# Gated cross-attention followed by a top-two mixture-of-experts feed-forward layer

A Trainium2 kernel in raw Bass, and a series of changes to it. Each change is traced through the code, then its result is given.

For each of 16 batch rows the kernel normalises the queries, scores them against K keys in PSUM, takes a masked softmax, transposes the probabilities in twelve chunks and multiplies them with the context rows in ctx_sb. The result is added to x_all, a router picks two experts per token, and the tokens are scattered into per-expert regions of DRAM. A second loop runs T tiles of 128 tokens through gate, up and down matmuls, and the two results per token are added back to x_all. The sync, gpsimd, scalar, vector and tensor engines each run their own stream, with small rings of SBUF slots and PSUM banks between them. Counted semaphores such as ctx_loaded, probsT_raw and probsT_done order the hand-overs between engines.

## The inputs

The reference program's inputs, by name, type and shape:

~~~text
x: float32 [16, 100, 128]
ctx_1024: float32 [16, 1444, 128]
mask_BxS2_fk0: float32 [16, 1444]
g_xattn: float32 [1]
g_ffn: float32 [1]
L0_xattn_w_input: float32 [1, 128]
L0_xattn_dot_scale: float32 [128]
L0_ffn_W_router: float32 [8, 128]
L0_ffn_W_gate: float32 [8, 512, 128]
L0_ffn_W_up: float32 [8, 512, 128]
L0_ffn_W_down: float32 [8, 128, 512]
~~~

## The kernel

This version passes the check below. Parts that the changes do not touch are left out, as marked.

~~~python
from contextlib import ExitStack
import concourse.bass as bass
from concourse import mybir
ALU = mybir.AluOpType
ACT = mybir.ActivationFunctionType
F32 = mybir.dt.float32
F32R = mybir.dt.float32r
I32 = mybir.dt.int32
U32 = mybir.dt.uint32
X = mybir.AxisListType.X
P = 128
CHUNKS = 12
GROUPS = 3
GROUP = CHUNKS // GROUPS
RING = 4
CTX_RING = 3
W_RING = 3
COL_RING = 3
YRING = 8
NEG = -1e30
LOWEST = -3.0e38
EPS = 1e-5
EULER = 2.718281828459045
def key_order(keys):
    rows = [P] * (CHUNKS - 1) + [keys - P * (CHUNKS - 1)]
    starts = [sum(rows[:c]) for c in range(CHUNKS)]
    return rows, starts
PARTS = [(b, b + 2) for b in range(0, 16, 2)]
EARLY_PART = 4
EARLY = 8
REGION = 1792
ROUNDED = {4: (0,), 5: (1,), 6: (2, 3), 7: (4,), 8: (5, 6), 9: (7,), 10: (8, 9), 11: (10,), 12: (11, 12), 13: (13,),
           14: (14, 15)}
TAIL_ROWS = 384
def build(nc, x, ctx, ctx_cols, mask, w_input, w_small, w_experts, out):
    Q, B, D = x.shape
    K = ctx.shape[1]
    E = w_small.shape[1] - 3
    W = w_experts.shape[1]
    F = W // 3 // E
    FC = F // P
    UP, DOWN = E * F, 2 * E * F
    WC, DC = DOWN // B, E * F // B
    rows, starts = key_order(K)
    BODY = P * (CHUNKS - 1)
    TAIL = K - BODY
    assert 0 < TAIL <= P
    group_start = [starts[g * GROUP] for g in range(GROUPS)] + [K]
    assert D == P and (GROUP + 1) * Q <= 512 and B % RING == 0 and F == 512
    TOKENS = B * Q
    LAST = len(PARTS) - 1
    SURE = PARTS[EARLY_PART][1] * Q
    T = (2 * TOKENS + E * (P - 1)) // P
    ROW = D + 2
    DUMMY = E * REGION
    LATE = T - EARLY
    LOOP, LOOP_END = 3 * RING, T - RING
    assert REGION >= TOKENS + P and REGION >= (TOKENS + P - 1) // P * P
    assert EARLY * P <= 2 * SURE - E * (P - 1) + P - 1 and PARTS[-1][1] == B
    CUTS = 4
    MAIN = Q // 16 * 16
    WIDE = (Q + 15) // 16 * 16
    PIECES = 3
    PIECE = mask.shape[1] // PIECES
    LOW = 64
    assert PIECE == 512 and K <= PIECES * PIECE and B * PIECES <= LOW
    SPREAD = TAIL_ROWS // P
    assert TAIL_ROWS >= (TOKENS - PARTS[-2][1] * Q) + P - 1 and PARTS[-2][1] * Q + TAIL_ROWS <= REGION
    CUT = B // CUTS
    QUARTER = E * F // 4
    assert [c for b in sorted(ROUNDED) for c in ROUNDED[b]] == list(range(B))
    assert (LOOP_END - LOOP) % YRING == 0 and T % YRING == 0 and EARLY < LOOP and EARLY <= YRING
    slots = nc.dram_tensor("slots", [DUMMY + P, ROW], F32).ap()
    results = nc.dram_tensor("results", [2 * TOKENS + YRING * P, D], F32).ap()
    with ExitStack() as stack:
        def sb(name, shape, dt=F32):
            return stack.enter_context(nc.sbuf_tensor(name, shape, dt))
        def sem(name):
            return stack.enter_context(nc.semaphore(name))
        psum = stack.enter_context(nc.psum_tensor("psum", [P, 8, 512], F32))
        scores_ps = psum[:, 0:3, :].rearrange("p a n -> p (a n)")
        ring_ps = [psum[:, 3 + g, :] for g in range(GROUPS)]
        router_ps = psum[:, 6, :]
        attn_ps = psum[:, 7, :]
        rank_ps = psum[:, 2, 424:512]
        last_rank_ps = psum[:, 6, 2 * P:512]
        gate_ps = [psum[:, 0, :], psum[:, 2, :]]
        up_ps = [psum[:, 1, :], psum[:, 3, :]]
        hidT_ps = psum[:, 4, :]
        rowT_ps = psum[:, 5, 0:P]
        y_ps = psum[:, 7, 0:D]
        identity = sb("identity", [P, P])
        x_all = sb("x_all", [Q, B, D])
        zeros = sb("zeros", [Q, K])
        small = sb("small", [P, 3 + E])
        ds_col, gates_in, wr_sb = small[:, 0:1], small[:, 1:3], small[:, 3:3 + E]
        wi_rows = sb("wi_rows", [Q, D])
        weighed = sb("weighed", [Q, D])
        input_dot = sb("input_dot", [Q, 2])
        above = sb("above", [Q, 2])
        tanh_g = sb("tanh_g", [P, 2])
        w_raw = sb("w_raw", [P, W_RING, WC])
        w_hi = sb("w_hi", [P, DOWN], F32R)
        w_lo = sb("w_lo", [P, DOWN], F32R)
        w_down = sb("w_down", [P, E * F])
        ctx_sb = sb("ctx_sb", [P, CTX_RING, CHUNKS, D])
        ctxT = sb("ctxT", [P, COL_RING, K])
        scores = sb("scores", [P, K])
        probs = sb("probs", [P, K])
        probsT = sb("probsT", [P, CHUNKS, Q])
        stats1 = sb("stats1", [Q, 2, 6])
        mv1 = sb("mv1", [Q, B, 2])
        back1 = sb("back1", [Q, B])
        var1 = sb("var1", [Q, B])
        rstd1 = sb("rstd1", [Q, B])
        xn = sb("xn", [Q, 2, D])
# ... lines 117 to 132 left out
        N = 2
        G = 2
# ... lines 135 to 185 left out
        y_sb = sb("y_sb", [P, YRING, D])
        ctx_flat = ctx_sb[0:Q, :, :, :].rearrange("p r c d -> p (r c d)")
        first_sb, second_sb = (ctx_flat[:, j * B * D:(j + 1) * B * D].rearrange("q (b d) -> q b d", d=D) for j in range(2))
        mask_rows = LOW + B * PIECES
        select = sb("select", [mask_rows, B * PIECES], F32R)
        mask_raw = w_lo[0:mask_rows, 0:PIECE].bitcast(F32)
        mask_split = sb("mask_split", [mask_rows, PIECE], F32R)
        first_rowT_ps = psum[:, 2, 0:P]
        silu = [probs[:, n * F:(n + 1) * F] for n in range(2)]
        hidden = [scores[:, n * F:(n + 1) * F] for n in range(2)]
        X_GROUPS = [(0, 2), (2, 4), (4, 8), (8, 12), (12, 16)]
# ... lines 197 to 201 left out
        mask_lo_done = sem("mask_lo_done")
        ctx_loaded = [sem(f"ctx_loaded{s}") for s in range(CTX_RING)]
        col_loaded = [sem(f"col_loaded{s}") for s in range(COL_RING)]
        wi_loaded = sem("wi_loaded")
        w_loaded = [sem(f"w_loaded{s}") for s in range(W_RING)]
# ... lines 207 to 275 left out
        y_raw = sem("y_raw")
        y_done = sem("y_done")
        y_stored = [sem(f"y_stored{s}") for s in range(YRING)]
        first_loaded = [sem(f"first_loaded{m}") for m in range(CUTS)]
        second_loaded = [sem(f"second_loaded{m}") for m in range(CUTS)]
        rest_loaded = [sem(f"rest_loaded{j}") for j in range(2)]
        first_added = sem("first_added")
        second_added = sem("second_added")
        out_stored = sem("out_stored")
        def wait(eng, semaphore, value):
            if not isinstance(value, int) or value > 0:
                eng.wait_ge(semaphore, value)
        def apart(eng):
            eng.nop(nofuse=True)
        def over_tiles(eng, step, after=None):
            for n in range(LOOP):
                step(0, n)
                if after:
                    after(n)
            with eng.Fori(0, (LOOP_END - LOOP) // YRING) as i:
                for k in range(LOOP, LOOP + YRING):
                    step(i, k)
            for n in range(LOOP_END, T + 2):
                step(0, n)
        def pairs(j, m):
            return results[j * TOKENS:(j + 1) * TOKENS, :].rearrange("(q b) d -> q b d", b=B)[0:MAIN, m * CUT:(m + 1) * CUT, :]
        def last_pairs(j):
            return results[j * TOKENS:(j + 1) * TOKENS, :].rearrange("(q b) d -> q b d", b=B)[MAIN:Q, :, :]
        block = stack.enter_context(nc.Block())
        @block.sync
        def _(sp):
            def load_x(g):
                b0, b1 = X_GROUPS[g]
                if g < 2:
                    sp.dma_start(x_all[:, b0:b1, :], x[:, b0:b1, :]).then_inc(x_loaded[g], 16)
                else:
                    sp.dma_start(x_all[0:MAIN, b0:b1, :], x[0:MAIN, b0:b1, :]).then_inc(x_loaded[g], 16)
                    sp.dma_start(x_all[MAIN:Q, b0:b1, :], x[MAIN:Q, b0:b1, :]).then_inc(x_loaded[g], 16)
            def load_ctx(b):
                s = b % CTX_RING
                sp.dma_start(ctx_sb[:, s, 0:CHUNKS - 1, :],
                             ctx[b, 0:BODY, :].rearrange("(p c) d -> p c d", c=CHUNKS - 1)).then_inc(ctx_loaded[s], 16)
                sp.dma_start(ctx_sb[0:TAIL, s, CHUNKS - 1, :], ctx[b, BODY:K, :]).then_inc(ctx_loaded[s], 16)
            def load_cols(b):
                sp.dma_start(ctxT[:, b % COL_RING, :], ctx_cols[b, :, 0:K]).then_inc(col_loaded[b % COL_RING], 16)
            def load_weights(b):
                wait(sp, w_lo_done, b - W_RING + 1)
                sp.dma_start(w_raw[:, b % W_RING, :], w_experts[:, b * WC:(b + 1) * WC]).then_inc(w_loaded[b % W_RING], 16)
            def load_down(m):
                at = m * QUARTER
                sp.dma_start(w_down[:, at:at + QUARTER], w_experts[:, DOWN + at:DOWN + at + QUARTER]).then_inc(down_loaded, 16)
            pieces = mask.rearrange("b (t n) -> (b t) n", n=PIECE)
            load_x(0)
            sp.dma_start(mask_raw[0:B * PIECES, :], pieces).then_inc(mask_loaded, 16)
            sp.dma_start(mask_raw[B * PIECES:LOW, :], pieces[0:LOW - B * PIECES, :]).then_inc(mask_loaded, 16)
            sp.dma_start(mask_raw[LOW:mask_rows, :], pieces).then_inc(mask_loaded, 16)
            load_cols(0)
            load_x(1)
            load_cols(1)
            load_ctx(0)
            load_x(2)
            load_cols(2)
            load_ctx(1)
            sp.wait_ge(scores_raw, 1)
            load_cols(COL_RING)
            load_ctx(2)
            load_x(3)
            for b in range(1, B - 2):
                if b + COL_RING < B:
                    sp.wait_ge(scores_raw, b + 1)
                    load_cols(b + COL_RING)
                sp.wait_ge(scores_done, b + 1)
                for c in ROUNDED.get(b + 1, ()):
# ... lines 349 to 367 left out
            def clear_tail(e):
                at = sp.value_load(tail_row[0:1, e:e + 1], min_val=0, max_val=DUMMY - TAIL_ROWS)
                sp.dma_start(slots[bass.ds(at, TAIL_ROWS), :].rearrange("(p r) d -> p r d", r=SPREAD),
                             empty[:, :, :]).then_inc(tails_stored, 16)
# ... lines 372 to 396 left out
        def _(pool):
            made = [0]
            def link(ins):
                made[0] += 1
                ins.then_inc(setup, 1)
                pool.wait_ge(setup, made[0])
            def root1(b0, b1):
                pool.wait_ge(mv1_done, b1)
                apart(pool)
                nc.gpsimd.tensor_scalar(var1[:, b0:b1], mv1[:, b0:b1, 1], EPS, None, ALU.add).then_inc(var1_done, b1 - b0)
                nc.gpsimd.tensor_scalar(back1[:, b0:b1], mv1[:, b0:b1, 0], -1.0, 0.0, ALU.mult, ALU.add).then_inc(back1_done, b1 - b0)
                pool.wait_ge(var1_done, b1)
                nc.gpsimd.tensor_tensor(rstd1[:, b0:b1], var1[:, b0:b1], power[:, 0:b1 - b0], ALU.pow).then_inc(rstd1_done, b1 - b0)
# ... lines 410 to 451 left out
            def normalise2(b):
                s = b % 2
                pool.wait_ge(rstd2_done, b + 1)
                pool.wait_ge(back2_done, b + 1)
                nc.gpsimd.tensor_scalar(pair_rows[:, b, :, 0:D], x_all[:, b, :].unsqueeze(1).to_broadcast([Q, 2, D]),
                                        back2[:, s:s + 1], rstd2[:, s:s + 1], ALU.add, ALU.mult).then_inc(xn2_done, 1)
            counted = [0]
            def chain(ins):
                counted[0] += 1
                ins.then_inc(gate_step, 1)
                pool.wait_ge(gate_step, counted[0])
# ... lines 463 to 483 left out
            def pair_landed(late):
                pool.wait_ge(scattered[late], sent[late])
            nc.gpsimd.memset(power[:, :], -0.5)
            link(nc.gpsimd.memset(identity[:, :], 0.0))
            nc.gpsimd.affine_select(out=identity[:, :], in_=identity[:, :], compare_op=ALU.not_equal, fill=1.0,
                                    base=0, pattern=[[-1, P]], channel_multiplier=1).then_inc(identity_done, 1)
            root1(0, 2)
# ... lines 491 to 525 left out
            def scatter_result(i, k):
# ... lines 527 to 529 left out
                pool.wait_ge(dest_done, n + 1)
                if k % 2 == 0 and k < LOOP_END:
                    wait(pool, y_stored[(k - 1) % YRING], i * 16 + 16 * ((k + YRING - 1) // YRING) if k else 0)
                apart(pool)
                nc.gpsimd.indirect_dma_start(results, bass.IndirectOffsetOnAxis(ap=dest[:, s:s + 1], axis=0),
# ... lines 535 to 543 left out
        def _(act):
            act.dma_start(small[:, :], w_small).then_inc(small_loaded, 16)
            act.dma_start(wi_rows[:, :], w_input.rearrange("o d -> (o d)").partition_broadcast(Q)).then_inc(wi_loaded, 16)
            def copy_qT(b):
                act.wait_ge(qT_raw, b + 1)
                nc.scalar.activation(qT[:, b % 2, :], ring_ps[0][:, GROUP * Q:GROUP * Q + Q],
                                     ACT.Identity, scale=ds_col).then_inc(qT_done, 1)
            def copy_probsT(b, g):
                act.wait_ge(probsT_raw, b * GROUPS + g + 1)
                n = rows[g * GROUP]
                nc.scalar.activation(probsT[0:n, g * GROUP:(g + 1) * GROUP, :],
                                     ring_ps[g][0:n, 0:GROUP * Q].rearrange("p (c q) -> p c q", c=GROUP),
                                     ACT.Copy).then_inc(probsT_done, 1)
            def copy_xn2T(b):
                act.wait_ge(xn2T_raw, b + 1)
                nc.scalar.activation(xn2T[:, :], router_ps[:, 0:Q], ACT.Copy).then_inc(xn2T_done, 1)
            def round_weights(b):
                act.wait_ge(w_loaded[b % W_RING], 16 * (b // W_RING + 1))
                apart(act)
                nc.scalar.activation(w_hi[:, b * WC:(b + 1) * WC], w_raw[:, b % W_RING, :], ACT.Copy).then_inc(w_hi_done, 1)
            def exp_gap(p):
                b0, b1 = PARTS[p]
                act.wait_ge(gap_done, p + 1)
                nc.scalar.activation(ratio[:, b0:b1], gap[:, b0:b1], ACT.Exp).then_inc(ratio_done, 1)
            def step(b):
                if b >= 1:
                    for g in range(GROUPS):
                        copy_probsT(b - 1, g)
                if 0 <= b - 2 < B - 3:
                    copy_xn2T(b - 2)
                if b + 1 < B:
                    copy_qT(b + 1)
                if b < B:
                    act.wait_ge(negmax_done, b + 1)
                    nc.scalar.activation(probs[0:Q, :], scores[0:Q, :], ACT.Exp, bias=negmax[:, b % 2:b % 2 + 1],
                                         accum_out=rowsum[:, b % RING:b % RING + 1]).then_inc(probs_done, 1)
                    if b == 0:
                        nc.scalar.activation(tanh_g[:, :], gates_in, ACT.Tanh).then_inc(tanh_done, 1)
                    if 4 <= b and b % 2 == 0:
                        exp_gap((b - 4) // 2)
                    for c in ROUNDED.get(b, ()):
                        round_weights(c)
# ... lines 586 to 592 left out
            def rowT_high(i, k, source=rowT_ps):
                n = i * YRING + k
                act.wait_ge(rowT_raw, n + 1)
                nc.scalar.activation(rowT_hi[:, k % 2, :], source, ACT.Copy).then_inc(rowT_hi_done, 1)
            def tile_step(i, k):
                n = i * YRING + k
                if 0 < k and k + 1 < T and k != EARLY - 1:
                    rowT_high(i, k + 1)
                if k == 2:
# ... lines 602 to 614 left out
                if k - 2 >= 0:
                    s = (k - 2) % YRING
                    act.wait_ge(y_raw, n - 1)
                    wait(act, y_stored[s], i * 16 + 16 * ((k - 2) // YRING))
                    nc.scalar.activation(y_sb[:, s, :], y_ps, ACT.Copy).then_inc(y_done, 1)
            rowT_high(0, 0, first_rowT_ps)
            copy_xn2T(B - 3)
            for g in range(GROUPS):
                copy_probsT(B - 1, g)
            exp_gap(LAST - 1)
# ... lines 625 to 639 left out
        def _(dve):
            def statistics1(b):
                s = b % 2
                for g, (b0, b1) in enumerate(X_GROUPS):
                    if b == b0:
                        dve.wait_ge(x_loaded[g], 16 if g < 2 else 32)
                nc.vector.bn_stats(stats1[:, s, :], x_all[:, b, :]).then_inc(stats1_done, 1)
                dve.wait_ge(stats1_done, b + 1)
                apart(dve)
                nc.vector.bn_aggr(mv1[:, b, :], stats1[:, s, :]).then_inc(mv1_done, 1)
            def weigh_input(b):
                s = b % 2
                dve.wait_ge(xn_done, b + 1)
                nc.vector.tensor_tensor_reduce(out=weighed[:, :], in0=xn[:, s, :], in1=wi_rows[:, :], scale=1.0, scalar=0.0,
                                               op0=ALU.mult, op1=ALU.add,
                                               accum_out=input_dot[:, s:s + 1]).then_inc(input_dot_done, 1)
            def attention_gain(b):
                dve.wait_ge(probs_done, b + 1)
                nc.vector.reciprocal(recip[:, :], rowsum[:, b % RING:b % RING + 1]).then_inc(recip_done, 1)
                dve.wait_ge(recip_done, b + 1)
                if b == 0:
                    dve.wait_ge(tanh_done, 1)
                nc.vector.tensor_scalar(gain[:, :], recip[:, :], tanh_g[0:Q, 0:1], None, ALU.mult).then_inc(gain_done, 1)
            def residual(b):
                dve.wait_ge(gain_done, b + 1)
                dve.wait_ge(attn_raw, b + 1)
                nc.vector.scalar_tensor_tensor(out=x_all[:, b, :], in0=attn_ps[0:Q, 0:D], scalar=gain[:, :],
                                               in1=x_all[:, b, :], op0=ALU.mult, op1=ALU.add).then_inc(x2_done, 1)
            def statistics2(b):
# ... lines 669 to 675 left out
            def split_weights(b):
                dve.wait_ge(w_hi_done, b + 1)
                apart(dve)
                nc.vector.tensor_tensor(w_lo[:, b * WC:(b + 1) * WC], w_raw[:, b % W_RING, :],
                                        w_hi[:, b * WC:(b + 1) * WC].bitcast(F32), ALU.subtract).then_inc(w_lo_done, 1)
            def masked_max(b):
# ... lines 682 to 684 left out
                apart(dve)
                nc.vector.tensor_tensor_reduce(out=scores[0:Q, :], in0=scores_ps[0:Q, 0:K], in1=zeros[:, :],
                                               scale=1.0, scalar=LOWEST, op0=ALU.add, op1=ALU.max,
                                               accum_out=rowmax[:, s]).then_inc(scores_done, 1)
# ... lines 689 to 694 left out
            def link(ins):
                linked[0] += 1
                ins.then_inc(route_step, 1)
                dve.wait_ge(route_step, linked[0])
            def top_two(b):
                m = b % 2
                values = router_ps[0:Q, P:P + E]
                dve.wait_ge(logits_raw, b + 1)
                if b == 0:
                    dve.wait_ge(tables_done, 1)
                link(nc.vector.max(top[:, m, :], values))
                nc.vector.max_index(top_i[:, m, :], top[:, m, :], values).then_inc(logits_done, 1)
            def choose(p):
                b0, b1 = PARTS[p]
                dve.wait_ge(logits_done, b1)
                link(nc.vector.tensor_tensor(choice[:, p % 2, :, :, :], expert_f[:, :, :, :],
                                             top_i[:, :, 0:2].unsqueeze(3).to_broadcast([Q, N, 2, E]), ALU.is_equal))
                nc.vector.tensor_tensor(gap[:, b0:b1], top[:, :, 1], top[:, :, 0], ALU.subtract).then_inc(gap_done, 1)
                link(nc.vector.tensor_tensor(chosen[:, p, 0:N, :], choice[:, p % 2, :, 0, :], choice[:, p % 2, :, 1, :], ALU.add))
                link(nc.vector.tensor_tensor(passed[:, b0 + 1, :], passed[:, b0, :], chosen[:, p, 0, :], ALU.add))
                nc.vector.tensor_tensor(passed[:, b1, :], passed[:, b0 + 1, :], chosen[:, p, 1, :], ALU.add).then_inc(passed_done, 1)
                dve.wait_ge(passed_done, p + 1)
            def gate_pair(p):
                b0, b1 = PARTS[p]
                dve.wait_ge(ratio_done, p + 1)
                nc.vector.tensor_scalar(gate_den[:, :], ratio[:, b0:b1], 1.0, None, ALU.add).then_inc(gate_den_done, 1)
                dve.wait_ge(gate_den_done, p + 1)
                nc.vector.reciprocal(gate_up1[:, :], gate_den[:, :]).then_inc(gate_inverse_done, 1)
                dve.wait_ge(gate_inverse_done, p + 1)
                nc.vector.tensor_scalar(pair_rows[:, b0:b1, 0, D], gate_up1[:, :], tanh_g[0:Q, 1:2], None, ALU.mult).then_inc(gate_first_done, 1)
                dve.wait_ge(gate_first_done, p + 1)
                nc.vector.tensor_tensor(pair_rows[:, b0:b1, 1, D], pair_rows[:, b0:b1, 0, D], ratio[:, b0:b1], ALU.mult).then_inc(gates_done, 1)
            def ranks_of(p):
                return (last_rank_ps if p >= LAST - 1 else rank_ps)[0:Q, 0:(N + 1) * E].rearrange("q (b e) -> q b e", e=E)
            def place(p):
                b0, b1 = PARTS[p]
# ... lines 731 to 741 left out
                dve.wait_ge(rank_done, p + 1)
                with nc.allow_low_precision(reason="row numbers are whole and written as integers"):
                    nc.vector.tensor_reduce(slot_i[:, b0:b1, :], slot[:, :, :, :], axis=X, op=ALU.add).then_inc(placed, 1)
                dve.wait_ge(placed, p + 1)
            def tile_counts(late):
                link(nc.vector.tensor_scalar(ntiles_i[:, :], count_i[:, :], 7, None, ALU.logical_shift_right))
                link(nc.vector.tensor_copy(ntiles[:, :], ntiles_i[:, :]))
                if late:
                    link(nc.vector.tensor_tensor(ntiles[:, :], ntiles[:, :], early_tiles[:, :], ALU.subtract))
                link(nc.vector.tensor_tensor(earlier[:, :, :], lower[:, :, :],
                                             ntiles[:, :].unsqueeze(1).to_broadcast([Q, E, E]), ALU.mult))
            def tile_runs(late):
                link(nc.vector.tensor_reduce(tile_start[:, :], earlier[:, :, :], axis=X, op=ALU.add))
                link(nc.vector.tensor_tensor(tile_end[:, :], tile_start[:, :], ntiles[:, :], ALU.add))
                if late:
                    link(nc.vector.tensor_tensor(tile_start[:, :], tile_start[:, :], early_tiles[:, :], ALU.subtract))
                else:
                    link(nc.vector.tensor_scalar(tile_start[:, :], tile_start[:, :], float(EARLY), None, ALU.min))
                    link(nc.vector.tensor_scalar(tile_end[:, :], tile_end[:, :], float(EARLY), None, ALU.min))
                    link(nc.vector.tensor_tensor(early_tiles[:, :], tile_end[:, :], tile_start[:, :], ALU.subtract))
                link(nc.vector.scalar_tensor_tensor(out=origin[:, 0:E], in0=tile_start[:, :], scalar=-float(P),
                                                    in1=region[:, 0:E], op0=ALU.mult, op1=ALU.add))
                link(nc.vector.tensor_tensor(jump[:, :], origin[:, 1:E + 1], origin[:, 0:E], ALU.subtract))
            def tile_rows(late):
                nt = LATE if late else EARLY
                t0 = EARLY if late else 0
                link(nc.vector.tensor_tensor(reached[:, 0:nt, :], tile_f[:, 0:nt, :],
                                             tile_end[:, :].unsqueeze(1).to_broadcast([Q, nt, E]), ALU.is_ge))
                link(nc.vector.tensor_tensor(moved[:, 0:nt, :], reached[:, 0:nt, :],
                                             jump[:, :].unsqueeze(1).to_broadcast([Q, nt, E]), ALU.mult))
                link(nc.vector.tensor_reduce(tile_move[:, 0:nt], moved[:, 0:nt, :], axis=X, op=ALU.add))
                link(nc.vector.scalar_tensor_tensor(out=tile_at[:, 0:nt], in0=tile_move[:, 0:nt], scalar=origin[:, 0:1],
                                                    in1=step_f[:, 0:nt], op0=ALU.add, op1=ALU.add))
                nc.vector.tensor_scalar(tile_row[:, t0:t0 + nt], tile_at[:, 0:nt], float(DUMMY), None,
                                        ALU.min).then_inc(late_ready if late else early_ready, 1)
            def tile_experts(late):
                nt = LATE if late else EARLY
                t0 = EARLY if late else 0
                link(nc.vector.tensor_reduce(tile_sum[:, 0:nt], reached[:, 0:nt, :], axis=X, op=ALU.add))
                nc.vector.tensor_scalar(tile_expert[:, t0:t0 + nt], tile_sum[:, 0:nt], float(E - 1), None,
                                        ALU.min).then_inc(experts_ready, 1)
            def step(b):
                if b >= 2:
                    residual(b - 2)
                    statistics2(b - 2)
                if b >= 1:
                    attention_gain(b - 1)
                split = ROUNDED.get(b - 1, ())
                for c in split[:1]:
                    split_weights(c)
                masked_max(b)
                if b + 1 < B:
                    weigh_input(b + 1)
                if 4 <= b and b % 2 == 0:
                    place((b - 4) // 2)
                if b == 1:
                    for t in range(4, 8):
                        statistics1(t)
                if 3 <= b and b + 5 < B:
                    statistics1(b + 5)
                if 2 <= b < B - 1:
                    top_two(b - 2)
                if 3 <= b < B - 1 and b % 2 == 1:
                    choose((b - 3) // 2)
                if b == 12:
                    tile_counts(False)
                    tile_runs(False)
                if b == 14:
                    tile_rows(False)
                    tile_experts(False)
                if 4 <= b and b % 2 == 0:
                    gate_pair((b - 4) // 2)
                for c in split[1:]:
                    split_weights(c)
            nc.vector.memset(zeros[:, :], 0.0)
            dve.wait_ge(identity_done, 1)
            nc.vector.tensor_tensor(select[:, :], identity[0:mask_rows, 0:B * PIECES], identity[0:mask_rows, LOW:mask_rows],
                                    ALU.add).then_inc(select_done, 1)
            statistics1(0)
            statistics1(1)
            dve.wait_ge(mask_hi_done, 1)
            apart(dve)
            nc.vector.scalar_tensor_tensor(out=mask_split[LOW:mask_rows, :], in0=mask_raw[LOW:mask_rows, :], scalar=NEG,
                                           in1=mask_split[LOW:mask_rows, :].bitcast(F32), op0=ALU.mult,
                                           op1=ALU.subtract).then_inc(mask_lo_done, 1)
            dve.wait_ge(wi_loaded, 16)
            weigh_input(0)
            statistics1(2)
            statistics1(3)
            for b in range(B):
                step(b)
            def rowT_low(i, k, source=rowT_ps):
                n = i * YRING + k
                dve.wait_ge(rowT_hi_done, n + 1)
                nc.vector.tensor_tensor(rowT_lo[:, k % 2, :], source, rowT_hi[:, k % 2, :].bitcast(F32),
                                        ALU.subtract).then_inc(rowT_lo_done, 1)
            def tile_step(i, k):
                n = i * YRING + k
                if 0 < k and k + 1 < T and k != EARLY - 1:
                    rowT_low(i, k + 1)
                if k < T:
# ... lines 843 to 862 left out
            def between(n):
                if n == 3:
                    tile_counts(True)
                if n == 4:
                    tile_runs(True)
                if n == 5:
                    tile_rows(True)
                if n == 6:
                    tile_experts(True)
            def add_first(m):
                part = x_all[:, m * CUT:(m + 1) * CUT, :]
                dve.wait_ge(first_loaded[m], 16)
                if m == 0:
                    dve.wait_ge(rest_loaded[0], 16)
                nc.vector.tensor_tensor(part, part, first_sb[:, m * CUT:(m + 1) * CUT, :], ALU.add).then_inc(first_added, 1)
            def add_second(m):
                part = x_all[:, m * CUT:(m + 1) * CUT, :]
                dve.wait_ge(second_loaded[m], 16)
                if m == 0:
                    dve.wait_ge(rest_loaded[1], 16)
                dve.wait_ge(first_added, m + 1)
                nc.vector.tensor_tensor(part, part, second_sb[:, m * CUT:(m + 1) * CUT, :], ALU.add).then_inc(second_added, 1)
            residual(B - 2)
            statistics2(B - 2)
            attention_gain(B - 1)
            rowT_low(0, 0, first_rowT_ps)
            top_two(B - 3)
            choose(LAST - 1)
            place(LAST - 1)
            gate_pair(LAST - 1)
            rowT_low(0, 1)
            over_tiles(dve, tile_step, between)
            dve.wait_ge(xn2_done, B)
            for m in range(CUTS):
                add_first(m)
            for m in range(CUTS):
                add_second(m)
        @block.tensor
        def _(pe):
            pe.wait_ge(identity_done, 1)
            def keep_warm(n):
                for _ in range(n):
                    nc.tensor.matmul(ring_ps[GROUPS - 1][:, (GROUP - 1) * Q:GROUP * Q], identity[:, :], identity[:, 0:Q], start=True, stop=True)
            def transpose_q(b):
                pe.wait_ge(xn_done, b + 1)
                nc.tensor.transpose(ring_ps[0][:, GROUP * Q:GROUP * Q + Q], xn[:, b % 2, :],
                                    identity[0:Q, 0:Q]).then_inc(qT_raw, 1)
            def add_mask(b):
                pe.wait_ge(select_done, 1)
                pe.wait_ge(mask_lo_done, 1)
                wait(pe, scores_done, b)
                wait(pe, rank_done, (b - 3) // 2)
                for t, n in enumerate(range(0, K, PIECE)):
                    m = min(PIECE, K - n)
                    nc.tensor.matmul(scores_ps[0:Q, n:n + m], select[:, b * PIECES + t:b * PIECES + t + 1].to_broadcast([mask_rows, Q]), mask_split[:, 0:m], start=True, stop=False)
            def score(b):
                if b > 0:
                    add_mask(b)
                pe.wait_ge(qT_done, b + 1)
                pe.wait_ge(col_loaded[b % COL_RING], 16 * (b // COL_RING + 1))
                wait(pe, scores_done, b)
                wait(pe, rank_done, (b - 3) // 2)
                for n in range(0, K, 512):
                    m = min(512, K - n)
                    last = nc.tensor.matmul(scores_ps[0:Q, n:n + m], qT[:, b % 2, :], ctxT[:, b % COL_RING, n:n + m],
                                            start=False, stop=True)
                last.then_inc(scores_raw, 1)
            def transpose_probs(b):
                pe.wait_ge(probs_done, b + 1)
                for g in range(GROUPS):
                    for c in range(g * GROUP, (g + 1) * GROUP):
                        at = (c - g * GROUP) * Q
                        last = nc.tensor.transpose(ring_ps[g][0:rows[c], at:at + Q],
                                                   probs[0:Q, starts[c]:starts[c] + rows[c]], identity[0:Q, 0:Q])
                    last.then_inc(probsT_raw, 1)
            def attend(b, first_group, last_group):
                wait(pe, x2_done, b)
                pe.wait_ge(ctx_loaded[b % CTX_RING], 32 * (b // CTX_RING + 1))
                for g in range(first_group, last_group):
                    pe.wait_ge(probsT_done, b * GROUPS + g + 1)
                    for c in range(g * GROUP, (g + 1) * GROUP):
                        last = nc.tensor.matmul(attn_ps[0:Q, 0:D], probsT[0:rows[c], c, :], ctx_sb[0:rows[c], b % CTX_RING, c, :],
                                                start=(c == 0), stop=(c == CHUNKS - 1))
                if last_group == GROUPS:
                    last.then_inc(attn_raw, 1)
            def transpose_xn2(b):
                wait(pe, logits_done, b)
                pe.wait_ge(xn2_done, b + 1)
                nc.tensor.transpose(router_ps[:, 0:Q], pair_rows[:, b, 0, 0:D], identity[0:Q, 0:Q]).then_inc(xn2T_raw, 1)
            def route(b):
                if b == 0:
                    pe.wait_ge(small_loaded, 16)
                pe.wait_ge(xn2T_done, b + 1)
                nc.tensor.matmul(router_ps[0:Q, P:P + E], xn2T[:, :], wr_sb, start=True, stop=True).then_inc(logits_raw, 1)
            def ranks(p):
                b0, b1 = PARTS[p]
                pe.wait_ge(passed_done, p + 1)
                if p >= LAST - 1:
                    pe.wait_ge(logits_done, b1)
                else:
                    pe.wait_ge(scores_done, min(b1 + 3, B))
                out_ps = (last_rank_ps if p >= LAST - 1 else rank_ps)[0:Q, 0:(N + 1) * E]
                nc.tensor.matmul(out_ps, before[:, :], chosen[:, p, 0:N + 1, :].rearrange("q b e -> q (b e)"),
                                 start=True, stop=False)
                nc.tensor.matmul(out_ps, ones[:, :], passed[:, b0:b1 + 1, :].rearrange("q b e -> q (b e)"),
                                 start=False, stop=True).then_inc(rank_raw, 1)
            def step(b):
                score(b)
                if b >= 1:
                    transpose_probs(b - 1)
                if 2 <= b < B - 1:
                    transpose_xn2(b - 2)
                if b >= 1:
                    attend(b - 1, 0, 1)
                if b + 1 < B:
                    transpose_q(b + 1)
                if 2 <= b < B - 1:
                    route(b - 2)
                if b >= 1:
                    attend(b - 1, 1, 2)
                if 4 <= b and b % 2 == 0:
                    ranks((b - 4) // 2)
                if b >= 1:
                    attend(b - 1, 2, GROUPS)
            keep_warm(10)
            add_mask(0)
            transpose_q(0)
            keep_warm(2)
            for b in range(B):
                step(b)
            def transpose_rows(i, k, into=rowT_ps):
                n = i * YRING + k
                pe.wait_ge(row_loaded[k % YRING], i * 16 + 16 * (k // YRING + 1))
                wait(pe, rowT_lo_done, n)
                nc.tensor.transpose(into, row_in[:, k % YRING, 0:D], identity[:, :]).then_inc(rowT_raw, 1)
            def gate_up(i, k):
                n = i * YRING + k
# ... lines 1000 to 1003 left out
                for ps, col in ((gate_ps[o], 0), (up_ps[o], UP)):
                    hi, lo = (w[:, bass.ds(e * F + col, F)] for w in (w_hi, w_lo))
                    nc.tensor.matmul(ps, rowT_hi[:, o, :], hi, start=True, stop=False)
                    nc.tensor.matmul(ps, rowT_hi[:, o, :], lo, start=False, stop=False)
                    last = nc.tensor.matmul(ps, rowT_lo[:, o, :], hi, start=False, stop=True)
                last.then_inc(gate_up_raw, 1)
            def transpose_hidden(i, k):
                n = i * YRING + k
                pe.wait_ge(hidden_done, n + 1)
                wait(pe, hidT_done, n)
                for c in range(FC):
                    last = nc.tensor.transpose(hidT_ps[:, c * P:(c + 1) * P], hidden[k % 2][:, c * P:(c + 1) * P], identity[:, :])
                last.then_inc(hidT_raw, 1)
            def down(i, k):
# ... lines 1018 to 1022 left out
                for c in range(FC):
                    last = nc.tensor.matmul(y_ps, hidT[:, o, c * P:(c + 1) * P], w_down[:, bass.ds(e * F + c * P, P)],
                                            start=(c == 0), stop=(c == FC - 1))
                last.then_inc(y_raw, 1)
            def tile_step(i, k):
                if k == 0:
                    pe.wait_ge(rank_done, LAST)
                    transpose_xn2(B - 2)
                if 0 < k and k + 1 < T and k != EARLY - 1:
                    transpose_rows(i, k + 1)
                if k == EARLY:
# ... lines 1034 to 1050 left out
                if k - 2 >= 0:
                    down(i, k - 2)
            pe.wait_ge(scores_done, B)
            transpose_rows(0, 0, first_rowT_ps)
            transpose_xn2(B - 3)
            transpose_probs(B - 1)
            route(B - 3)
            pe.wait_ge(experts_ready, 1)
            pe.wait_ge(w_lo_done, B)
            gate_up(0, 0)
            ranks(LAST - 1)
            pe.wait_ge(probsT_done, B * GROUPS)
            transpose_rows(0, 1)
            attend(B - 1, 0, GROUPS)
            over_tiles(pe, tile_step)
_IN = ["x", "ctx", "ctx_cols", "mask", "w_input", "w_small", "w_experts"]
def kernel(**inputs):
    import numpy as np
    import concourse.bacc as bacc
    from concourse.bass_utils import run_bass_kernel_spmd
    a = {k: np.asarray(v) for k, v in inputs.items()}
    mask = a["mask_BxS2_fk0"]
    K = mask.shape[1]
    rows, _ = key_order(K)
    order = np.concatenate([np.arange(P) * (CHUNKS - 1) + c for c in range(CHUNKS - 1)] + [np.arange(P * (CHUNKS - 1), K)])
    E, F, D = a["L0_ffn_W_gate"].shape
    laid = {
        "x": a["x"].transpose(1, 0, 2),
        "ctx": a["ctx_1024"],
        "ctx_cols": np.pad(a["ctx_1024"][:, order, :].transpose(0, 2, 1), ((0, 0), (0, 0), (0, -K % 64))),
        "mask": np.pad(mask[:, order], ((0, 0), (0, -K % 512))),
        "w_input": a["L0_xattn_w_input"],
        "w_small": np.concatenate([
            a["L0_xattn_dot_scale"][:, None],
            np.broadcast_to(a["g_xattn"], (D, 1)), np.broadcast_to(a["g_ffn"], (D, 1)),
            a["L0_ffn_W_router"].T], axis=1),
        "w_experts": np.concatenate([
            a["L0_ffn_W_gate"].transpose(2, 0, 1).reshape(D, E * F),
            a["L0_ffn_W_up"].transpose(2, 0, 1).reshape(D, E * F),
            a["L0_ffn_W_down"].reshape(E, D, F // P, P).transpose(3, 0, 2, 1).reshape(P, E * F)], axis=1),
    }
    nc = bacc.Bacc("TRN2", target_bir_lowering=False, num_devices=1)
    arrays, args = {}, []
    for name in _IN:
        v = np.ascontiguousarray(laid[name])
        arrays[f"in_{name}"] = v
        args.append(nc.dram_tensor(f"in_{name}", v.shape, mybir.dt.from_np(v.dtype), kind="ExternalInput").ap())
    out = nc.dram_tensor("out_0", laid["x"].shape, F32, kind="ExternalOutput").ap()
    build(nc, *args, out)
    r = run_bass_kernel_spmd(nc, [arrays], core_ids=[0])
    return np.ascontiguousarray(np.asarray(r.results[0]["out_0"]).transpose(1, 0, 2))
~~~

## The check

Each version is built for the chip and then run in the instruction-level simulator with its race detector on. The run must end, and the outputs must be finite and agree with the reference within bounds. A version can fail by a data race (a PSUM bank conflict among them), a semaphore race, a deadlock, NaN or inf, wrong values, a read of memory that it has not written, or a refusal by the build. The simulator fills memory that was never written with NaN and refuses most reads of bytes that still belong to an earlier tile.

## Change 1, to the kernel above

~~~diff
--- before.py
+++ after.py
@@ -902,7 +902,7 @@
             pe.wait_ge(identity_done, 1)
             def keep_warm(n):
                 for _ in range(n):
-                    nc.tensor.matmul(ring_ps[GROUPS - 1][:, (GROUP - 1) * Q:GROUP * Q], identity[:, :], identity[:, 0:Q], start=True, stop=True)
+                    nc.tensor.matmul(attn_ps[:, 0:P], identity[:, :], identity[:, :], start=True, stop=True)
             def transpose_q(b):
                 pe.wait_ge(xn_done, b + 1)
                 nc.tensor.transpose(ring_ps[0][:, GROUP * Q:GROUP * Q + Q], xn[:, b % 2, :],
~~~

The change sends the keep_warm matmuls to attn_ps[:, 0:P], where they went to the last chunk's columns of ring_ps[GROUPS - 1]. Two things are to be checked: whether attend starts its sum in attn_ps afresh after those matmuls, and whether every partition of ring_ps[GROUPS - 1] that copy_probsT reads has been written by then.

`attend` passes `start=(c == 0)`, and its twelve matmuls all write `attn_ps[0:Q, 0:D]`. The Trainium skill's page on PSUM says that the first matmul of a group clears the written-bits of the bank and overwrites. The identity products that keep_warm leaves in attn_ps therefore never enter the sum, and this place holds.

`copy_probsT(b, 2)` takes n = rows[8] = 128 and reads `ring_ps[g][0:n, 0:GROUP * Q]`, all four chunks on all 128 partitions. `transpose_probs` writes `ring_ps[g][0:rows[c], at:at + Q]`: 128 partitions for chunks 8, 9 and 10, but only TAIL for chunk 11. The inputs give K as 1444, so TAIL is 36.

Columns 3Q to 4Q of bank 5 thus have partitions 36 to 127 unwritten when the scalar engine reaches `copy_probsT(0, 2)` in its `step(1)`; `rowT_ps` in that bank covers only columns 0 to 127 and comes after the batch loop. On a chip this is harmless, since attend reads only `probsT[0:rows[c], c, :]`, 36 rows of chunk 11. The simulator refuses the read of psum.

Verdict: it reads memory that it has not written, or goes out of bounds.

Result: the version read memory that it had not written, or went out of bounds.

~~~text
RuntimeError: Attempt to read data for psum tensor psum (id: 1) accessed memory that's partially uninitialized
~~~

## Change 2, to the kernel above

~~~diff
--- before.py
+++ after.py
@@ -22,7 +22,8 @@
 EPS = 1e-5
 EULER = 2.718281828459045
 def key_order(keys):
-    rows = [P] * (CHUNKS - 1) + [keys - P * (CHUNKS - 1)]
+    full, extra = divmod(keys, CHUNKS)
+    rows = [full + (c < extra) for c in range(CHUNKS)]
     starts = [sum(rows[:c]) for c in range(CHUNKS)]
     return rows, starts
 PARTS = [(b, b + 2) for b in range(0, 16, 2)]
@@ -42,9 +43,8 @@
     UP, DOWN = E * F, 2 * E * F
     WC, DC = DOWN // B, E * F // B
     rows, starts = key_order(K)
-    BODY = P * (CHUNKS - 1)
-    TAIL = K - BODY
-    assert 0 < TAIL <= P
+    full = K // CHUNKS
+    extra = K - full * CHUNKS
     group_start = [starts[g * GROUP] for g in range(GROUPS)] + [K]
     assert D == P and (GROUP + 1) * Q <= 512 and B % RING == 0 and F == 512
     TOKENS = B * Q
@@ -313,11 +313,12 @@
                     sp.dma_start(x_all[MAIN:Q, b0:b1, :], x[MAIN:Q, b0:b1, :]).then_inc(x_loaded[g], 16)
             def load_ctx(b):
                 s = b % CTX_RING
-                sp.dma_start(ctx_sb[:, s, 0:CHUNKS - 1, :],
-                             ctx[b, 0:BODY, :].rearrange("(p c) d -> p c d", c=CHUNKS - 1)).then_inc(ctx_loaded[s], 16)
-                sp.dma_start(ctx_sb[0:TAIL, s, CHUNKS - 1, :], ctx[b, BODY:K, :]).then_inc(ctx_loaded[s], 16)
+                sp.dma_start(ctx_sb[0:full, s, :, :],
+                             ctx[b, 0:full * CHUNKS, :].rearrange("(p c) d -> p c d", c=CHUNKS)).then_inc(ctx_loaded[s], 16)
+                sp.dma_start(ctx_sb[full:full + 1, s, 0:extra, :],
+                             ctx[b, full * CHUNKS:K, :].rearrange("(p c) d -> p c d", p=1)).then_inc(ctx_loaded[s], 16)
             def load_cols(b):
-                sp.dma_start(ctxT[:, b % COL_RING, :], ctx_cols[b, :, 0:K]).then_inc(col_loaded[b % COL_RING], 16)
+                sp.dma_start(ctxT[:, b % COL_RING, :], ctx_cols[b, :, :]).then_inc(col_loaded[b % COL_RING], 16)
             def load_weights(b):
                 wait(sp, w_lo_done, b - W_RING + 1)
                 sp.dma_start(w_raw[:, b % W_RING, :], w_experts[:, b * WC:(b + 1) * WC]).then_inc(w_loaded[b % W_RING], 16)
@@ -902,7 +903,7 @@
             pe.wait_ge(identity_done, 1)
             def keep_warm(n):
                 for _ in range(n):
-                    nc.tensor.matmul(ring_ps[GROUPS - 1][:, (GROUP - 1) * Q:GROUP * Q], identity[:, :], identity[:, 0:Q], start=True, stop=True)
+                    nc.tensor.matmul(attn_ps[:, 0:P], identity[:, :], identity[:, :], start=True, stop=True)
             def transpose_q(b):
                 pe.wait_ge(xn_done, b + 1)
                 nc.tensor.transpose(ring_ps[0][:, GROUP * Q:GROUP * Q + Q], xn[:, b % 2, :],
@@ -1072,12 +1073,12 @@
     mask = a["mask_BxS2_fk0"]
     K = mask.shape[1]
     rows, _ = key_order(K)
-    order = np.concatenate([np.arange(P) * (CHUNKS - 1) + c for c in range(CHUNKS - 1)] + [np.arange(P * (CHUNKS - 1), K)])
+    order = np.concatenate([np.arange(rows[c]) * CHUNKS + c for c in range(CHUNKS)])
     E, F, D = a["L0_ffn_W_gate"].shape
     laid = {
         "x": a["x"].transpose(1, 0, 2),
         "ctx": a["ctx_1024"],
-        "ctx_cols": np.pad(a["ctx_1024"][:, order, :].transpose(0, 2, 1), ((0, 0), (0, 0), (0, -K % 64))),
+        "ctx_cols": a["ctx_1024"][:, order, :].transpose(0, 2, 1),
         "mask": np.pad(mask[:, order], ((0, 0), (0, -K % 512))),
         "w_input": a["L0_xattn_w_input"],
         "w_small": np.concatenate([
~~~

The change splits the keys almost evenly over twelve chunks in key_order, load_ctx and the host's order, drops the padding of ctx_cols, and points keep_warm at attn_ps. Two things are to be checked: whether every row that copy_probsT reads from ring_ps is written by transpose_probs, and whether the two DMAs of load_ctx place each key at the row and chunk that order gives it.

The inputs give K as 1444, so full is 120 and extra is 4. rows is 121 for chunks 0 to 3 and 120 for chunks 4 to 11. `copy_probsT` reads rows[0] = 121, rows[4] = 120 and rows[8] = 120 partitions, and within each group of four chunks `transpose_probs` writes that same number. Every element read is written, without help from keep_warm. The identity products now in attn_ps are overwritten by the matmul with `start=(c == 0)`, ahead of `residual`.

The first DMA of `load_ctx` splits keys 0 to 1439 as "(p c)" with c = 12, so key 12p + c lands at partition p, chunk c. The second puts keys 1440 to 1443 on partition 120, chunks 0 to 3, which is again 12 * 120 + c. The host's order lists `np.arange(rows[c]) * CHUNKS + c`, the same key at starts[c] + p, for both ctx_cols and mask.

Both DMAs still add 16 each, so `attend` still waits for 32 per load. ctx_cols now has exactly K columns, the width of a ctxT slot.

Verdict: it passes the check.

Result: the version passed the check.

## Change 3, on top of change 2

~~~diff
--- before.py
+++ after.py
@@ -903,7 +903,7 @@
             pe.wait_ge(identity_done, 1)
             def keep_warm(n):
                 for _ in range(n):
-                    nc.tensor.matmul(attn_ps[:, 0:P], identity[:, :], identity[:, :], start=True, stop=True)
+                    nc.tensor.matmul(ring_ps[GROUPS - 1][:, (GROUP - 1) * Q:GROUP * Q], identity[:, :], identity[:, 0:Q], start=True, stop=True)
             def transpose_q(b):
                 pe.wait_ge(xn_done, b + 1)
                 nc.tensor.transpose(ring_ps[0][:, GROUP * Q:GROUP * Q + Q], xn[:, b % 2, :],
~~~

The change moves the keep_warm matmuls from attn_ps[:, 0:P] to Q columns of ring_ps[GROUPS - 1]. Two things are to be checked: whether the keep_warm writes to ring_ps[GROUPS - 1] stay clear of the results that transpose_probs puts there for copy_probsT, and whether attn_ps needs no write before the first matmul of attend.

`keep_warm(10)` and `keep_warm(2)` are both issued before `for b in range(B): step(b)` on the tensor engine, and they write columns 3Q to 4Q of bank 5. The first `transpose_probs` comes in `step(1)`. The Trainium skill's page on TensorE says that matmuls start and complete in program order, so chunk 11's transpose lands in those columns after the identity products.

With K = 1444, rows[8] to rows[11] are all 120. `copy_probsT(b, 2)` reads 120 partitions, and each of the four transposes has written 120, with `probsT_raw` raised only behind the last one. What keep_warm left on partitions 120 to 127 is never read.

In bank 7, `attend` starts with c = 0 and `start=True`, which overwrites `attn_ps[0:Q, 0:D]`. The other eleven matmuls name the same region, and `residual` reads exactly `attn_ps[0:Q, 0:D]` after `attn_raw`. Later `down` writes all of y_ps, again with `start=(c == 0)`, before `y_raw`. No read of the bank needs an earlier write.

Verdict: it passes the check.

Result: the version passed the check.

## Change 4, on top of change 2

~~~diff
--- before.py
+++ after.py
@@ -804,14 +804,16 @@
                     top_two(b - 2)
                 if 3 <= b < B - 1 and b % 2 == 1:
                     choose((b - 3) // 2)
+                if 4 <= b and b % 2 == 0:
+                    gate_pair((b - 4) // 2)
                 if b == 12:
                     tile_counts(False)
+                if b == 13:
                     tile_runs(False)
                 if b == 14:
                     tile_rows(False)
+                if b == 15:
                     tile_experts(False)
-                if 4 <= b and b % 2 == 0:
-                    gate_pair((b - 4) // 2)
                 for c in split[1:]:
                     split_weights(c)
             nc.vector.memset(zeros[:, :], 0.0)
@@ -901,9 +903,9 @@
         @block.tensor
         def _(pe):
             pe.wait_ge(identity_done, 1)
-            def keep_warm(n):
+            def keep_warm(n, into=ring_ps[GROUPS - 1][:, (GROUP - 1) * Q:GROUP * Q]):
                 for _ in range(n):
-                    nc.tensor.matmul(attn_ps[:, 0:P], identity[:, :], identity[:, :], start=True, stop=True)
+                    nc.tensor.matmul(into, identity[:, :], identity[:, 0:Q], start=True, stop=True)
             def transpose_q(b):
                 pe.wait_ge(xn_done, b + 1)
                 nc.tensor.transpose(ring_ps[0][:, GROUP * Q:GROUP * Q + Q], xn[:, b % 2, :],
~~~

The change runs gate_pair before the early tile tables, moves tile_runs and tile_experts one step later each, and gives keep_warm a default target in ring_ps[GROUPS - 1]. Two things are to be checked: whether gate_pair's wait on ratio_done can be met without later work of the vector engine, and whether earlier, ntiles and reached keep their values until tile_runs and tile_experts read them.

`choose(p)` runs in the vector engine's step 2p + 3 and raises gap_done to p + 1; `gate_pair(p)` follows in step 2p + 4. `exp_gap(p)` raises ratio_done in the scalar engine's step 2p + 4, behind waits on probsT_raw, xn2T_raw, qT_raw and negmax_done. On the vector engine `masked_max`, `weigh_input` and `top_two` of that step stand ahead of `gate_pair`. The calls it now precedes, `tile_counts` at 12 and `tile_rows` at 14, add only to route_step and early_ready, which none of those scalar waits names, nor any wait in the tensor engine's `step`.

`tile_counts(False)` writes ntiles and earlier at step 12, and `tile_rows(False)` writes reached at step 14. Each write goes through `link`, which waits for its completion. The same buffers are written next by the late calls, in `between` at n = 3 and 5, after all 16 steps. `tile_runs` at 13 and `tile_experts` at 15 read intact values. The tensor engine waits for experts_ready only after its `step(15)`, so `score(15)` and `attend(13, ...)`, which the vector engine's step 15 follows, are already issued.

keep_warm's columns are rewritten by chunk 11's transpose on the 120 partitions that `copy_probsT` reads.

Verdict: it passes the check.

Result: the version passed the check.

## Change 5, on top of change 2

~~~diff
--- before.py
+++ after.py
@@ -1073,7 +1073,7 @@
     mask = a["mask_BxS2_fk0"]
     K = mask.shape[1]
     rows, _ = key_order(K)
-    order = np.concatenate([np.arange(rows[c]) * CHUNKS + c for c in range(CHUNKS)])
+    order = np.concatenate([np.arange(P) * (CHUNKS - 1) + c for c in range(CHUNKS - 1)] + [np.arange(P * (CHUNKS - 1), K)])
     E, F, D = a["L0_ffn_W_gate"].shape
     laid = {
         "x": a["x"].transpose(1, 0, 2),
~~~

The change builds the host's order from eleven strided chunks of P keys and a tail, while key_order and load_ctx stay as they are. Two things are to be checked: whether ctx_cols and mask list the keys in one and the same order, and whether each column of probs stands for the key in the ctx_sb row that attend multiplies it with.

Both `ctx_cols` and `mask` are indexed with the one array `order`, whose 11 * 128 strided entries and K - 1408 tail entries name every key once. Column j of the scores and column j of the mask therefore belong to the same key. The maximum and the row sum of the softmax do not depend on the order, so each column of probs is the right weight for key order[j].

`load_ctx` splits the keys as "(p c)" with c = 12, so `ctx_sb[p, s, c, :]` holds key 12p + c. `transpose_probs` cuts probs at starts[c], and `attend` multiplies row p of that slice with row p of chunk c. In chunk 0, row 1 of the slice is column 1, and the new order has key 11 there, while ctx_sb has key 12.

In chunk 1 the offset grows. starts[1] is rows[0] = 121, as K is 1444; order[121] is 11 * 121 = 1331, and row 0 of chunk 1 is key 1. Every shape and wait still fits, so the run ends, but the weights multiply other keys' context rows, and `residual` adds that sum to x_all.

Verdict: it gives wrong values.

Result: the version gave wrong values.

~~~text
output 0 (16, 100, 128): relative error 1.065e-01 (under 2e-2 is asked for); farthest at (0, 89, 116): -1.5970569849014282 for -0.17854243516921997
~~~
